# A change to a kernel

A Trainium2 kernel in raw Bass. Each change is traced through the code before it is run; then its result is given, and at the end why.

## The inputs

From the reference program:

~~~python
kernel_name = 'mk_perceiver_d2_seqx_r4_2e2080'
~~~

The reference program's inputs, by name, type and shape:

~~~text
x: float32 [1, 256, 512]
ctx_2048: float32 [1, 4096, 512]
L0_xattn_Wq: float32 [512, 512]
L0_xattn_Wk: float32 [512, 512]
L0_xattn_Wv: float32 [512, 512]
L0_attn_Wq: float32 [512, 512]
L0_attn_bq: float32 [512]
L0_attn_Bq: float32 [16, 512]
L0_attn_Aq: float32 [512, 16]
L0_attn_Wk: float32 [512, 512]
L0_attn_bk: float32 [512]
L0_attn_Bk: float32 [16, 512]
L0_attn_Ak: float32 [512, 16]
L0_attn_Wv: float32 [512, 512]
L0_attn_bv: float32 [512]
L0_attn_Bv: float32 [16, 512]
L0_attn_Av: float32 [512, 16]
L0_attn_Wo: float32 [512, 512]
L0_attn_bo: float32 [512]
L0_attn_Bo: float32 [16, 512]
L0_attn_Ao: float32 [512, 16]
L0_ffn_gate_w: float32 [16, 512]
L0_ffn_w_gate: float32 [16, 512, 352]
L0_ffn_w_up: float32 [16, 512, 352]
L0_ffn_w_down: float32 [16, 352, 512]
L0_ffn_ws_gate: float32 [512, 704]
L0_ffn_ws_up: float32 [512, 704]
L0_ffn_ws_down: float32 [704, 512]
L1_xattn_wq: float32 [512, 512]
L1_xattn_bq: float32 [512]
L1_xattn_wkv: float32 [1024, 512]
L1_xattn_bkv: float32 [1024]
L1_xattn_wp: float32 [512, 512]
L1_xattn_bp: float32 [512]
L1_attn_wq: float32 [512, 512]
L1_attn_wk: float32 [512, 128]
L1_attn_wv: float32 [512, 128]
L1_attn_wo: float32 [512, 512]
L1_ffn_wg: float32 [32, 512]
L1_ffn_w1: float32 [32, 512, 192]
L1_ffn_v1: float32 [32, 512, 192]
L1_ffn_w2: float32 [32, 192, 512]
~~~

## The kernel

This version passes the check below. Parts that the changes do not touch are left out, as marked.

~~~python
from contextlib import ExitStack
import concourse.bass as bass
import numpy as np
from concourse import mybir
F32 = mybir.dt.float32
F32R = mybir.dt.float32r
F16 = mybir.dt.float16
BF16 = mybir.dt.bfloat16
I32 = mybir.dt.int32
ALU = mybir.AluOpType
ACT = mybir.ActivationFunctionType
AX = mybir.AxisListType.X
P = 128
D = 512
NC = D // P
# ... lines 16 to 18 left out
MT = M // P
# ... lines 20 to 136 left out
XH = 32
# ... lines 138 to 166 left out
def stage_cross0(nc, g, A):
    with ExitStack() as ctx:
# ... lines 169 to 172 left out
        HH, HP, HG = XH // 2, XH // 4, XH // 8
        HW = HH * XHD
        STEPS = 2 * MT
        SLOTS = 4
# ... lines 177 to 181 left out
        ctx_raw = sb("ctx_raw", [P, SLOTS, NC * P], F32)
        ctx_loaded = [sem(f"ctx_loaded{n}") for n in range(SLOTS)]
# ... lines 184 to 203 left out
        ctx_hi = sb("ctx_hi", [P, SLOTS, NC * P], F32R)
        ctx_lo = sb("ctx_lo", [P, SLOTS, NC * P], F32R)
# ... lines 206 to 210 left out
        k_raw = sb("k_raw", [P, SLOTS, HW], F32)
# ... lines 212 to 215 left out
        probs = [sb("probs", [P, HG, 4 * L], F32), w_raw]
# ... lines 217 to 222 left out
        (ctx_hi_ready, ctx_split, consts_ready, k_projected, v_projected, k_squared, k_copied, k_step, k_scaled,
         k_stacked, vals_ready, scores_ready, probs_ready, pv_done, acc_taken) = (
             sem(n) for n in (
                 "ctx_hi_ready", "ctx_split", "consts_ready", "k_projected", "v_projected", "k_squared", "k_copied",
                 "k_step", "k_scaled", "k_stacked", "vals_ready", "scores_ready",
                 "probs_ready", "pv_done", "acc_taken"))
# ... lines 229 to 238 left out
        k_part, v_part = kv_bank[:, 0:HW], spare_bank[:, HW:2 * HW]
        def turns(eng, body, rounds=MT // SLOTS - 1):
            for half in range(2):
                at = half * MT
                body(at, 0, at)
                with eng.Fori(0, rounds) as i:
                    for u in range(SLOTS):
                        body(4 * i + at + 1 + u, (1 + u) % SLOTS, at + 1)
                for n in range(at + 1 + SLOTS * rounds, at + MT):
                    body(n, n % SLOTS, n)
        def half_of(n):
            return n // MT
        with nc.Block() as block:
            @block.sync
            def _(sp):
# ... lines 254 to 260 left out
                def load_next(n, s, at):
                    row = (n + SLOTS) % MT if isinstance(n, int) else n + SLOTS - (MT if at >= MT else 0)
                    sp.wait_ge(ctx_split, n + 1)
                    load_context(sp, s, row)
                for n in range(1, SLOTS):
# ... lines 266 to 271 left out
                for n in range(2, SLOTS):
# ... lines 273 to 277 left out
                def body(n, s, at):
                    if at + 2 * SLOTS < STEPS:
                        load_next(n + SLOTS, s, at)
                    if EARLY_LOADS <= at < EARLY_LOADS + NC:
                        load_early(at - EARLY_LOADS)
                    if at + 2 < STEPS:
                        turn(n + 2, (s + 2) % SLOTS, at + 2)
                turns(sp, body, MT // SLOTS - 3)
            @block.gpsimd
            def _(pool):
                pool.memset(vals[:, :, :, XHD:XHD + 1], 1.0).then_inc(consts_ready, 1)
            @block.tensor
            def _(pe):
                def project(s, c, out, at):
                    a = [b[:, s, c * P:(c + 1) * P] for b in (ctx_hi, ctx_lo)]
                    w = [b[:, c, at:at + HW] for b in (w_hi, w_lo)]
                    return product3(pe, out, a, w, c == 0, c == NC - 1)
                def keys(n, s, half, out):
                    pe.wait_ge(ctx_split, n + 1)
                    for c in range(NC):
                        if isinstance(n, int) and n == 0:
                            pe.wait_ge(w_split, c + 1)
                        last = project(s, c, out, half * D)
                    last.then_inc(k_projected, 1)
                def values(s, half, out, cs=range(NC)):
                    for c in cs:
                        last = project(s, c, out, half * D + HW)
                        if c == NC - 1:
                            last.then_inc(v_projected, 1)
                def score(n, s, half, grp):
                    pe.wait_ge(probs_ready, 4 * n + grp + 1)
                    for b in range(2):
                        for a in range(2):
                            rows = slice(64 * a, 64 * a + 64)
                            last = pe.matmul(s_bank[2 * (grp % 2) + a][:, b * L:(b + 1) * L],
                                             keysT[rows, s % 2, 2 * grp + b, :],
                                             q_rows[rows, half * HP + 2 * grp + b, :], start=True, stop=True)
                    last.then_inc(scores_ready, 1)
                def weigh(n, s, grp):
                    pe.wait_ge(probs_ready, 4 * n + grp + 1 + 2)
                    for q in range(4):
                        at = (q % 2) * 2 * L + (q // 2) * L
                        last = pe.matmul(acc[grp // 2][32 * q:32 * q + XHD + 1, (grp % 2) * L:(grp % 2 + 1) * L],
                                         vals[:, s % 2, 4 * grp + q, :], probs[s % 2][:, grp, at:at + L],
                                         start=False, stop=False, skip_group_check=True)
                    last.then_inc(pv_done, 1)
                def clear():
                    for b in acc:
                        pe.matmul(b, g.zeros[:, 0:P], g.zeros[:, :], start=True, stop=False, skip_group_check=True)
                pe.wait_ge(wq_loaded, 16)
                for t in range(NT):
                    for c in range(NC):
                        last = pe.matmul(s_bank[t], g.xnT[:, c, t * P:(t + 1) * P], wq[:, c, :],
                                         start=(c == 0), stop=(c == NC - 1))
                    last.then_inc(q_projected, 1)
                keys(0, 0, 0, k_part)
                keys(1, 1, 0, spare_bank[:, 0:HW])
                values(0, 0, spare_bank[:, HW:2 * HW])
                pe.wait_ge(k_copied, 1)
                keys(2, 2, 0, k_part)
                pe.wait_ge(q_stacked, 1)
                for p in range(XP):
                    o16 = (acc + s_bank[2:4])[p // 4].bitcast(F16)
                    for t in range(NT):
                        last = pe.transpose(o16[:, (p % 4) * L + t * P:(p % 4) * L + (t + 1) * P],
                                            q_stack[:, t, 2 * p:2 * p + 2, :, :].rearrange("p h s d -> p (h s d)"),
                                            g.ident16[:, :])
                    if p % 4 == 3:
                        last.then_inc(q_turned, 1)
                pe.wait_ge(q_placed, 4)
                clear()
                pe.wait_ge(consts_ready, 1)
                def body(n, s, at):
                    half = half_of(at)
                    pe.wait_ge(keys_turned[s % 2], 8 * (n - s % 2) + 16)
                    for grp in (0, 1):
                        score(n, s, half, grp)
                    if at + 3 < STEPS:
                        pe.wait_ge(k_copied, n + 3)
                        if at + 3 == MT:
                            pe.wait_ge(w_split, 2 * NC)
# ... lines 359 to 365 stand in the diff
                        for grp in (2, 3):
                            weigh(n - 1, (s + 3) % SLOTS, grp)
                    if at == MT:
                        pe.wait_ge(acc_taken, 2)
# ... lines 370 to 377 stand in the diff
            @block.scalar
            def _(act):
                def round_w(half, c):
                    act.wait_ge(w_loaded[half][c], 16)
                    cols = slice(half * D, (half + 1) * D)
                    act.activation(w_hi[:, c, cols], w_raw[:, c, cols], ACT.Copy).then_inc(w_rounded, 1)
                def take_keys(n, s, src):
                    act.wait_ge(k_projected, n + 1)
                    act.activation(sq[:, s % 2, :], src, ACT.Square).then_inc(k_squared, 1)
                    act.activation(k_raw[:, s, :], src, ACT.Copy).then_inc(k_copied, 1)
                def take_values(n, s, src):
                    act.wait_ge(v_projected, n + 1)
                    act.activation(vals[:, s % 2, :, 0:XHD], heads_of(src, XHD), ACT.Copy).then_inc(vals_ready, 1)
                act.sem_inc(probs_ready, 2)
                for c in range(NC):
                    round_w(0, c)
                for t in range(NT):
                    act.wait_ge(q_projected, t + 1)
                    act.activation(q_sq[:, t, :], s_bank[t], ACT.Square).then_inc(q_squared, 1)
                take_keys(0, 0, k_part)
                act.wait_ge(v_projected, 1)
                take_keys(1, 1, spare_bank[:, 0:HW])
                take_values(0, 0, spare_bank[:, HW:2 * HW])
                for c in range(NC):
                    round_w(1, c)
                for b in (0, 2):
                    act.wait_ge(q_turned, b + 1)
                    act.activation(q_rows[:, 4 * b:4 * b + 4, :].rearrange("p a n -> p (a n)"),
                                   (acc + s_bank[2:4])[b].bitcast(F16), ACT.Copy).then_inc(q_placed, 1)
                act.wait_ge(k_step, 1)
                take_keys(2, 2, k_part)
                def body(n, s, at):
                    def exps(grp):
                        act.wait_ge(scores_ready, 4 * n + grp + 1)
                        if at:
                            act.wait_ge(pv_done, 4 * n + grp - 3)
                        act.activation(probs[s % 2][:, grp, :],
                                       g.psum[:, 2 + 2 * (grp % 2):4 + 2 * (grp % 2), :].rearrange("p b n -> p (b n)"),
                                       ACT.Exp).then_inc(probs_ready, 1)
                    if at == 1:
                        act.wait_ge(w_split, 2 * NC)
                    exps(0)
                    exps(1)
                    if at == MT:
                        act.wait_ge(pv_done, 4 * MT + HG)
                        act.activation(oT[:, 0:2, :].rearrange("p a n -> p (a n)"), acc[0],
                                       ACT.Copy).then_inc(acc_taken, 1)
                    if at + 3 < STEPS:
                        if s % 2:
                            act.wait_ge(k_step, 6 * n + 7)
                        take_keys(n + 3, (s + 3) % SLOTS, k_part)
# ... lines 429 to 434 stand in the diff
            def _(dve):
                def split_ctx(n, s):
                    dve.wait_ge(ctx_loaded[s], 16 * (n // 4 + 1) if isinstance(n, int) else n * 4 + 16 - 4 * s)
                    dve.tensor_copy(ctx_hi[:, s, :], ctx_raw[:, s, :]).then_inc(ctx_hi_ready, 1)
                    dve.wait_ge(ctx_hi_ready, n + 1)
                    dve.tensor_tensor(ctx_lo[:, s, :], ctx_raw[:, s, :], ctx_hi[:, s, :].bitcast(F32),
                                      ALU.subtract).then_inc(ctx_split, 1)
                def split_w(half, c):
                    dve.wait_ge(w_rounded, NC * half + c + 1)
                    cols = slice(half * D, (half + 1) * D)
                    dve.tensor_tensor(w_lo[:, c, cols], w_raw[:, c, cols], w_hi[:, c, cols].bitcast(F32),
                                      ALU.subtract).then_inc(w_split, 1)
                def norm_two(n):
                    count = n * (K_STEPS // 2)
                    dve.wait_ge(k_squared, n + 2)
                    dve.tensor_reduce(ss[:, :], sq[:, :, :].rearrange("p a (h d) -> p (a h) d", d=XHD), AX,
                                      ALU.add).then_inc(k_step, 1)
                    dve.wait_ge(k_step, count + 1)
                    dve.tensor_scalar(ms[:, :], ss[:, :], 1.0 / XHD, RMS_EPS, ALU.mult, ALU.add).then_inc(k_step, 1)
                    dve.wait_ge(k_step, count + 2)
                    rsqrt(dve, rs[:, :], ms[:, :], rs_tmp[:, :], k_step, count + 2)
                def stack(n, s):
                    scale = rs[:, (s % 2) * HH:(s % 2 + 1) * HH].unsqueeze(2).to_broadcast([P, HH, XHD])
                    raw3, k3 = heads_of(k_raw[:, s, :], XHD), heads_of(kn[:, :], XHD)
                    dve.wait_ge(k_copied, n + 1)
                    now = k_stack[:, s % 2, :, :, :]
                    if not (isinstance(n, int) and n < 2):
                        dve.wait_ge(keys_turned[s % 2], 8 * (n - s % 2))
                    dve.tensor_tensor(now[:, :, 0, :], raw3, scale, ALU.mult).then_inc(k_scaled, 1)
                    dve.tensor_tensor(k3, raw3, scale, ALU.mult).then_inc(k_scaled, 1)
                    dve.wait_ge(k_scaled, 3 * n + 2)
                    dve.tensor_tensor(now[:, :, 2, :], k3, now[:, :, 0, :],
                                      ALU.subtract).then_inc(k_scaled, 1)
                    dve.wait_ge(k_scaled, 3 * n + 3)
                    dve.tensor_copy(now[:, :, 1::2, :], now[:, :, 0::2, :]).then_inc(k_stacked, 1)
                dve.sem_inc(pv_done, HG)
                split_ctx(0, 0)
                for c in range(NC):
                    split_w(0, c)
                split_ctx(1, 1)
                split_ctx(2, 2)
                for t in range(NT):
                    dve.wait_ge(q_squared, t + 1)
                    dve.tensor_reduce(q_ss[:, t * XH:(t + 1) * XH], heads_of(q_sq[:, t, :], XHD), AX,
                                      ALU.add).then_inc(q_step, 1)
                dve.wait_ge(q_step, NT)
                dve.tensor_scalar(q_ss[:, :], q_ss[:, :], XHD * RMS_EPS, None, ALU.add).then_inc(q_step, 1)
                dve.wait_ge(q_step, NT + 1)
                rsqrt(dve, q_rs[:, :], q_ss[:, :], q_tmp[:, :], q_step, NT + 1)
                count = NT + 1 + RSQRT_STEPS
                for t in range(NT):
                    scale = q_rs[:, t * XH:(t + 1) * XH].unsqueeze(2).to_broadcast([P, XH, XHD])
                    raw3 = heads_of(s_bank[t], XHD)
                    dve.tensor_tensor(q_stack[:, t, :, 0, :], raw3, scale, ALU.mult).then_inc(q_step, 1)
                    dve.tensor_tensor(heads_of(qn[:, t, :], XHD), raw3, scale, ALU.mult).then_inc(q_step, 1)
                for t in range(NT):
                    dve.wait_ge(q_step, count + 2 * NT)
                    dve.tensor_tensor(q_stack[:, t, :, 1, :], heads_of(qn[:, t, :], XHD), q_stack[:, t, :, 0, :],
                                      ALU.subtract).then_inc(q_step, 1)
                dve.wait_ge(q_step, count + 3 * NT)
                dve.tensor_copy(q_stack[:, :, :, 2:4, :].rearrange("p t h s d -> p (t h) (s d)"),
                                q_stack[:, :, :, 0:2, :].rearrange("p t h s d -> p (t h) (s d)")
                                ).then_inc(q_stacked, 1)
                norm_two(0)
                stack(0, 0)
                stack(1, 1)
                for b in (1, 3):
                    dve.wait_ge(q_turned, b + 1)
                    dve.tensor_copy(q_rows[:, 4 * b:4 * b + 4, :].rearrange("p a n -> p (a n)"),
                                    (acc + s_bank[2:4])[b].bitcast(F16)).then_inc(q_placed, 1)
                split_ctx(3, 3)
                def early(k):
                    i, step = k // 5, k % 5
                    if step == 0:
                        for m in range(NC):
                            dve.wait_ge(early_loaded[NC * i + m], 16)
                    w = (g.x1_wq, g.x1_wp)[i]
                    grid_step(dve, step, [w[:, m, :] for m in range(NC)], e_grid[:, i, :], e_per_grid[:, i, :],
                              early_grid, i * GRID_STEPS[-1] * NC)
                def body(n, s, at):
                    if at + 4 < STEPS:
                        dve.wait_ge(v_projected, n + 1)
                        split_ctx(n + 4, s)
                    if at == MT:
                        dve.wait_ge(pv_done, 4 * MT + HG)
                        dve.tensor_copy(oT[:, 2:4, :].rearrange("p a n -> p (a n)"), acc[1]).then_inc(acc_taken, 1)
                    if s % 2 == 0 and at + 3 < STEPS:
                        norm_two(n + 2)
                    if at + 2 < STEPS:
                        stack(n + 2, (s + 2) % SLOTS)
# ... lines 525 to 529 left out
                turns(dve, body, MT // SLOTS - 2)
# ... lines 531 to 563 left out
def attention_core(nc, g, tag, pairs, scale, q_of, k_of, pv_of, mask, outT):
    LAG, TAKE_LAG, S_BANKS, SLOTS = 4, 2, 4, 5
    items = pairs * NT
    with ExitStack() as ctx:
# ... lines 568 to 571 left out
        masked = sb("masked", [P, SLOTS, 2, L], F32) if mask is not None else None
        probs = sb("probs", [P, SLOTS, 2, L], F32)
# ... lines 574 to 578 left out
        (scores_ready, masked_ready, peak_ready, shift_ready, exps_ready, inverse_ready, probs_a_ready, probs_b_ready, turned,
         probsT_ready, pv_done) = (sem(n) for n in ("scores_ready", "masked_ready", "peak_ready", "shift_ready",
                                                    "exps_ready", "inverse_ready", "probs_a_ready", "probs_b_ready", "turned",
                                                    "probsT_ready", "pv_done"))
        with nc.Block() as block:
            @block.tensor
            def _(pe):
                def turn(i):
# ... lines 587 to 590 left out
                    for kt in range(NT):
                        for a in range(2):
                            n = kt * 2 + a
                            last = pe.transpose(g.bank[4 + i % 2][:, n * P:(n + 1) * P],
                                                probs[:, i % SLOTS, a, kt * P:(kt + 1) * P], g.ident[:, :])
                    last.then_inc(turned, 1)
                def values(p):
                    pe.wait_ge(probsT_ready, NT * p + NT)
                    for v, a, kt, o, start in pv_of(p):
                        last = pe.matmul(o, v, probsT[:, p % 2, kt, a, :], start=start, stop=True,
                                         skip_group_check=True)
                    last.then_inc(pv_done, 1)
                for i in range(items + LAG + 1):
# ... lines 604 to 611 left out
                    if n >= 0 and n % 2:
                        values(n // 2)
            @block.vector
            def _(dve):
                def scores_of(i):
                    return g.bank[i % S_BANKS][:, :].rearrange("p (a k) -> p a k", a=2)
                def hide(i):
                    dve.wait_ge(scores_ready, i + 1)
                    if i >= SLOTS:
                        dve.wait_ge(exps_ready, 2 * (i - SLOTS) + 2)
                    dve.tensor_tensor(masked[:, i % SLOTS, :, :], scores_of(i),
                                      mask[:, i % 2, :].unsqueeze(1).to_broadcast([P, 2, L]),
                                      ALU.add).then_inc(masked_ready, 1)
                def find_peak(i):
# ... lines 626 to 628 left out
                    else:
                        dve.wait_ge(masked_ready, i + 1)
                        s = masked[:, i % SLOTS, :, :]
# ... lines 632 to 638 left out
                def divide(i):
                    dve.wait_ge(inverse_ready, i + 1)
                    dve.tensor_scalar(probs[:, i % SLOTS, 1, :], probs[:, i % SLOTS, 1, :],
# ... lines 642 to 654 left out
                dve.wait_ge(pv_done, pairs)
                dve.tensor_copy(outT[:, 0:2, :].rearrange("p c n -> p (c n)"), g.bank[6][:, :])
            @block.gpsimd
            def _(pool):
                for i in range(items):
                    pool.wait_ge(inverse_ready, i + 1)
                    pool.tensor_scalar(probs[:, i % SLOTS, 0, :], probs[:, i % SLOTS, 0, :],
                                       inverse[:, i, 0:1], None, ALU.mult).then_inc(probs_a_ready, 1)
            @block.scalar
            def _(act):
                def exps(i):
                    act.wait_ge(shift_ready, i + 1)
                    if i >= SLOTS:
                        act.wait_ge(turned, i - SLOTS + 1)
                    for a in range(2):
                        s = (masked[:, i % SLOTS, a, :] if mask is not None
                             else g.bank[i % S_BANKS][:, a * L:(a + 1) * L])
                        act.activation(probs[:, i % SLOTS, a, :], s, ACT.Exp, bias=shift[:, i, a:a + 1],
                                       scale=scale, accum_out=total[:, i, a:a + 1]).then_inc(exps_ready, 1)
                def take(i):
                    p, t = i // 2, i % 2
                    act.wait_ge(turned, i + 1)
                    if p >= 2:
                        act.wait_ge(pv_done, p - 1)
# ... lines 679 to 686 left out
                act.wait_ge(pv_done, pairs)
# ... lines 688 to 832 left out
def stage_attn1(nc, g, A):
    with ExitStack() as ctx:
# ... lines 835 to 857 left out
        (wq_loaded, wk_loaded, wv_loaded, wo_loaded, k_cleared, mask_cleared, mask_cut, mask_made, v_cleared,
         k_done, k_taken, k_stored, k_placed, q_done, q_taken, q_placed, v_done, v_taken, tops_ready, tops_read, peak_turned,
         peak_taken, peak_placed, scores_ready, probs_ready, pv_done, inverted, divided, out_done) = (
             sem(n) for n in (
# ... lines 862 to 864 left out
                 "scores_ready", "probs_ready", "pv_done", "inverted", "divided", "out_done"))
# ... lines 866 to 872 left out
        with nc.Block() as block:
# ... lines 874 to 912 left out
            def _(pe):
# ... lines 914 to 942 left out
                def weigh(n):
# ... lines 944 to 953 left out
                    last.then_inc(pv_done, 1)
# ... lines 955 to 1006 left out
            def _(dve):
# ... lines 1008 to 1020 left out
                for p in range(PAIRS):
                    dve.wait_ge(pv_done, 2 * p + 2)
# ... lines 1023 to 1030 left out
            def _(act):
# ... lines 1032 to 1042 left out
                for n in range(B_KV):
                    act.wait_ge(scores_ready, n + 1)
                    if n >= 2:
                        act.wait_ge(pv_done, n - 1)
# ... lines 1047 to 1050 left out
def grid_step(dve, step, tiles, grid, per_grid, done, count):
    def col(a, i):
        return a[:, i:i + 1]
    T = range(len(tiles))
# ... lines 1055 to 1079 left out
def stage_cross1(nc, g, A):
    with ExitStack() as ctx:
# ... lines 1082 to 1094 left out
        with ExitStack() as c2:
# ... lines 1096 to 1133 left out
            CHUNKS, UNITS, STEPS, BANKS = MT // 4, 4, 4, 4
# ... lines 1135 to 1383 left out
        with ExitStack() as c4:
            RING, LAG, BANKS = Y_PAIRS, 4, 4
            probs = sb("probs", [P, Y_PAIRS, 2 * L], F32, c4)
            warm = sb("warm", [P, 1], F32, c4)
            s_ready, probs_ready, pv_done, added = (
                sem(n) for n in ("s_ready", "probs_ready", "pv_done", "added"))
# ... lines 1390 to 1397 left out
            with nc.Block() as block:
# ... lines 1399 to 1426 left out
                def _(act):
                    def body(T, v, first, prep):
                        for p in range(0, Y_PAIRS, 2):
                            n = 8 * T + p
                            act.wait_ge(s_ready, n + 2)
                            act.wait_ge(pv_done, n + 2)
# ... lines 1433 to 1440 left out
                def _(pe):
# ... lines 1442 to 1449 left out
                    def values(T, v, p):
                        for a in range(2):
                            h = 2 * p + a
                            grp, q = h // 4, h % 4
                            last = pe.matmul(g.bank[4 + grp // 2][32 * q:32 * q + 32, (grp % 2) * L:(grp % 2 + 1) * L],
                                             vals[:, T, h * Y_HD:(h + 1) * Y_HD], probs[:, p, a * L:(a + 1) * L],
                                             start=False, stop=False, skip_group_check=True)
                        if p in pe_sums(v):
                            last = add_up(p, probs)
                        last.then_inc(pv_done, 1)
                    def body(T, v, first, prep):
# ... lines 1461 to 1463 left out
                        for p in range(0, Y_PAIRS, LAG):
# ... lines 1465 to 1475 left out
                            if p >= LAG or not first:
                                pe.wait_ge(probs_ready, n + BANKS)
                                for b in range(LAG):
                                    if p >= LAG:
                                        values(T, v, p + b - LAG)
                                    else:
                                        values(T - 1, v - 1, p + b - LAG + Y_PAIRS)
                    pe.sem_inc(pv_done, RING)
# ... lines 1484 to 1486 left out
                    for p in range(Y_PAIRS - LAG, Y_PAIRS):
                        values(MT - 1, 3, p)
# ... lines 1489 to 2210 left out
~~~

## The check

Each version is built for the chip and then run in the instruction-level simulator with its race detector on. The run must end, and the outputs must be finite and agree with the reference within bounds. A version can fail by a data race, a semaphore race, a deadlock, NaN or inf, wrong values, a read of memory that it has not written, or a refusal by the build. The simulator fills memory that was never written with NaN and refuses most reads of bytes that still belong to an earlier tile.

## Change 1, to the kernel above

~~~diff
--- before.py
+++ after.py
@@ -359,7 +359,7 @@
                         keys(n + 3, (s + 3) % SLOTS, half_of(at + 3), k_part)
                     pe.wait_ge(vals_ready, n + 1)
                     if at + 1 < STEPS:
-                        values((s + 1) % SLOTS, half_of(at + 1), v_part, range(NC // 2))
+                        values((s + 1) % SLOTS, half_of(at + 1), v_part, range(NC))
                     for grp in (2, 3):
                         score(n, s, half, grp)
                     if at:
@@ -370,8 +370,6 @@
                         clear()
                     for grp in (0, 1):
                         weigh(n, s, grp)
-                    if at + 1 < STEPS:
-                        values((s + 1) % SLOTS, half_of(at + 1), v_part, range(NC // 2, NC))
                 turns(pe, body)
                 for grp in (2, 3):
                     weigh(STEPS - 1, (STEPS - 1) % SLOTS, grp)
@@ -429,6 +427,7 @@
                     exps(2)
                     exps(3)
                     if at + 1 < STEPS:
+                        act.wait_ge(pv_done, 4 * n + HG)
                         take_values(n + 1, s + 1, v_part)
                 turns(act, body)
             @block.vector
~~~

### Trace

1. Hunk 1 (PE `body`): `values` for step n+1 runs all four chunks into `v_part` before `score` 2 and 3. Hunk 2 removes the second `values` call, at the end of `body`; no wait goes with it. Hunk 3 (ACT `body`) adds `act.wait_ge(pv_done, 4 * n + HG)` before `take_values(n + 1, ...)`. Touched: `v_part` (`spare_bank`), `vals[:, s % 2]`, `ctx_hi`/`ctx_lo`, `v_projected`, `pv_done`.

2. Does `v_projected` keep its count? `values` increments only at `c == NC - 1`. The prologue gives 1 for step 0, and body n still gives one, bringing it to n+2. Before, half the chunks came early and the rest last; now `range(NC)` includes chunk 3. One increment per step remains.

3. What did the late increment protect? `take_values(n+1)` overwrites `vals` slot (n+1)%2, which holds step n-1. Its readers include `weigh(n - 1, ..., grp)` for groups 2 and 3, which formerly preceded the increment on PE. Now they follow it, so `v_projected` alone no longer covers them.

4. Does the new wait cover them? HG = 32//8 = 4, and `dve.sem_inc(pv_done, HG)` starts the count at 4. `weigh(m, grp)` brings it to 4+4m+grp+1. For m = n-1, grp = 3 this is 4n+4, exactly `4 * n + HG`. n=0: 4, the seed alone, with no previous reader. n=1: 8, after weigh(0,3). n=MT: 4·MT+4, the same number that the `oT` copy uses. The last `take_values` is in body STEPS-2, guarded by `at + 1 < STEPS`. The Trainium skill's TensorE page says matmuls complete in program order, so the last matmul's increment covers its group. The reuse is ordered.

5. Can different increments meet the n=0 wait? DVE's seed precedes the DVE work that leads to `q_stacked`, and PE waits for `q_stacked` before any `weigh`. PE's pv increments therefore follow the seed, and the threshold 4 needs the seed. No ambiguity arises.

6. Can ACT stall PE? For weigh(n-1,3) PE must first pass score(n,2) at `probs_ready` 4n+3 and score(n,3) at 4n+4. With the initial 2, these are exps(n,0) and exps(n,1), both before the new wait on ACT. weigh(n-1,3) needs 4n+2, already met. `keys(n+3)` needs `k_copied` n+3 from ACT body n-1, and `ctx_split` n+4 from DVE body n-1. `vals_ready` n+1 comes from ACT body n-1 too. No requirement comes from after the new wait. At n=MT, weigh(MT-1) precedes PE's wait on `acc_taken`, so the clear is outside this wait's chain.

7. Is `v_part` free for the two moved chunks? `pe.wait_ge(vals_ready, n + 1)` stands directly before the call and means ACT has read step n's values. Accumulation starts at c=0 and stops at c=3, now with no matmuls between; `kv_bank`, `s_bank` and `acc` are named separately. The next write waits for `vals_ready` n+2. Closed.

8. Are the operands ready earlier? `values(n+1)` reads context slot (s+1)%4. `keys(n+1)` already waited for `ctx_split` n+2 on this queue. For the half-1 weights, PE waits `w_split` 2*NC at `at + 3 == MT`, before the first half-1 values at n=MT-1.

9. Does the earlier `v_projected` release DVE too soon? DVE body n waits for n+1, then `split_ctx(n + 4, s)` rewrites slot s. Its readers are keys(n) and values(n); both are complete at that count. `stack` uses `k_copied` and `keys_turned`, `norm_two` uses `k_squared`, and the `oT` copy waits on `pv_done`. None of them borrows the old position.

10. Does SP's `turn(n+2)` into `keysT` depend on the position? Its waits are in left-out lines, so this cannot be settled.

11. Is the wait expression legal in the dynamic loop? `4 * n + grp - 3` on the same semaphore is already used with the loop's n, so `4 * n + HG` has the same form. No operand or allocation is new.

12. Weighing: the riskiest access is ACT's write of `vals` slot (n+1)%2 against weigh(n-1, 2..3). The added `pv_done` wait closes it at the exact count, and no cycle follows. The forecast is a pass, with the unseen `turn` waits as the remaining doubt.

Verdict before the run: it passes the check (chance of passing: 88 in 100).

### Result

The version passed the check. It also gave the right result on a Trainium2 chip.

## Why change 1 passed

A near version failed with a data race:

~~~text
RaceCondition: Single-core race (core 0)
WRITE(x0_vals) without proper synchronization with prior op READ(x0_vals) which is PE instruction #187, but this WRITE is only synchronized with PE instructions through #186.
Prior Instruction I-717 :  PE Matmult wait:S[x0_probs_ready]>=R[PE_tmp_714] out=[dt.float32@psum_set+512:[[4096, 17], [1, 256]]] in=[dt.float32@x0_probs_set+2048:[[4096, 128], [1, 256]], dt.float32@x0_vals_set+136:[[544, 128], [1, 17]]] start_tensor_calc=False stop_tensor_calc=False tile_size=(128, 32) tile_position=(0, 0) 
[cut]
~~~

From that version to this one:

~~~diff
--- before.py
+++ after.py
@@ -428,4 +428,5 @@
                     exps(3)
                     if at + 1 < STEPS:
+                        act.wait_ge(pv_done, 4 * n + HG)
                         take_values(n + 1, s + 1, v_part)
                 turns(act, body)
~~~

The change moves the last matmul of `values` for step n+1, and with it the `v_projected` increment, ahead of `weigh(n - 1, ...)` for groups 2 and 3. ACT's `take_values(n + 1, ...)` then writes `vals[:, s % 2]`, the slot step n-1 used, and `v_projected` no longer shows that those two groups have been read. The added `act.wait_ge(pv_done, 4 * n + HG)` does. The seed is 4, and `weigh(n - 1, 3)` brings the count to 4 + 4(n-1) + 4 = 4n + 4, which is the wait's value. Matmuls complete in program order, as the Trainium skill's TensorE page says.

The near version lacks only that wait. Its message names a read of `x0_vals_set+136`: 136 = 8·17 is slot 0, head 8, the first head of group 2. The output at `x0_psum_set+512` and the input at `x0_probs_set+2048` fit group 2 as well. The write is ordered only through PE instruction #186, and the read is #187, so the first `weigh` matmul after the moved increment is uncovered. Likely it is `weigh(0, 2)` against `take_values(2)`; the message does not name the step. That wait-free ordering was protected before by the late second call of `values`. The rule, that a reused slot read by one engine and overwritten by another needs a wait reaching its last reader, comes from the code and the message.

The trace in hindsight. The forecast was right. Steps 3 and 4 decided it: step 3 saw that `v_projected` had ceased to cover groups 2 and 3, and step 4 recounted `pv_done` to exactly 4n + 4, with 8 at n=1. The near version's race confirms step 3's finding. Recounts of step 6 (`probs_ready` 4n+3, 4n+4 and 4n+2) and step 9 (`v_projected` n+1 after both readers of the context slot) also hold. Step 10 rested on the left-out lines of `turn` and said so; the passing run settles that doubt for this version.

To carry over. When a semaphore increment moves earlier on PE, list the reads that used to precede it and check, by counting the seed and all increments, that another wait of the overwriting engine reaches the last of them.
